# A change to a kernel

A Trainium2 kernel in Tile. Each change is traced through the code before it is run; then its result is given, and at the end why.

## The inputs

The reference program's inputs, by name, type and shape:

~~~text
L0_attn_hidden_states: float32 [8, 256, 256]
L0_attn_Wq: float32 [2048, 256]
L0_attn_Wk: float32 [2048, 256]
L0_attn_Wv: float32 [4096, 256]
L0_attn_Wo: float32 [256, 4096]
L0_attn_Wq_conv: float32 [2048, 128, 4]
L0_attn_bq_conv: float32 [2048]
L0_attn_Wk_conv: float32 [2048, 128, 4]
L0_attn_bk_conv: float32 [2048]
L0_attn_Wg: float32 [16, 256]
L0_attn_bg: float32 [16]
L0_attn_Wb: float32 [16, 256]
L0_attn_bb: float32 [16]
L0_ffn_gate_w: float32 [256, 7]
L0_ffn_expert_bias: float32 [7]
L0_ffn_shared_w1: float32 [1, 256, 256]
L0_ffn_shared_w2: float32 [1, 128, 256]
L0_ffn_routed_w1: float32 [7, 256, 256]
L0_ffn_routed_w2: float32 [7, 128, 256]
L1_attn_w_qkv: float32 [768, 256]
L1_attn_w_swiglu: float32 [2048, 256]
L1_attn_w_out: float32 [256, 1024]
L1_ffn_gate_w: float32 [8, 256]
L1_ffn_w1: float32 [8, 176, 256]
L1_ffn_w2: float32 [8, 176, 256]
L1_ffn_w3: float32 [8, 256, 176]
L1_ffn_sw1: float32 [352, 256]
L1_ffn_sw2: float32 [352, 256]
L1_ffn_sw3: float32 [256, 352]
L2_attn_wq: float32 [256, 256]
L2_attn_bq: float32 [256]
L2_attn_wk: float32 [256, 256]
L2_attn_bk: float32 [256]
L2_attn_wv: float32 [256, 256]
L2_attn_bv: float32 [256]
L2_attn_wo: float32 [256, 256]
L2_attn_bo: float32 [256]
L2_ffn_Wsh_up: float32 [2, 256, 128]
L2_ffn_Wsh_down: float32 [2, 128, 256]
L2_ffn_Wrt_up: float32 [16, 256, 128]
L2_ffn_Wrt_down: float32 [16, 128, 256]
L2_ffn_W_router: float32 [256, 16]
L3_attn_Wq: float32 [16, 256]
L3_attn_Wk: float32 [16, 256]
L3_attn_Wog: float32 [256, 256]
L3_attn_Wig: float32 [256, 256]
L3_attn_g_weight: float32 [256]
L3_ffn_W_router: float32 [8, 256]
L3_ffn_W_sgate: float32 [1, 256]
L3_ffn_Ws_gate_up: float32 [256, 1408]
L3_ffn_Ws_down: float32 [704, 256]
L3_ffn_We_gate_up: float32 [8, 256, 352]
L3_ffn_We_down: float32 [8, 176, 256]
~~~

## The kernel

This version passes the check below. Parts that the changes do not touch are left out, as marked.

~~~python
from contextlib import ExitStack
import numpy as np
import concourse.bass as bass
import concourse.tile as tile
from concourse import mybir
from concourse._compat import with_exitstack
F32 = mybir.dt.float32
I32 = mybir.dt.int32
AF = mybir.ActivationFunctionType
ALU = mybir.AluOpType
AX = mybir.AxisListType
PSUM = bass.MemoryType.PSUM
DRAM = bass.MemoryType.DRAM
P = 128
B, S, D = 8, 256, 256
T = B * S
NT = T // P
NB = T // 512
KD2 = D // P
CAP = T // 7
NEG = -1.0e30
TILES = {e: (2 * T + e * (P - 1)) // P for e in (8, 16)}
def _constants():
    c = {}
    i = np.arange(P)
    eye = np.eye(P, dtype=np.float32)
    c["ident"] = eye
    c["triu"] = (i[:, None] <= i[None, :]).astype(np.float32)
    c["ones"] = np.ones((P, P), np.float32)
    c["maskneg"] = np.where(i[None, :] <= i[:, None], 0.0, NEG).astype(np.float32)
    c["blk"] = ((i[:, None] <= i[None, :]) & (i[:, None] // 32 == i[None, :] // 32)).astype(np.float32)
    z = np.zeros((P, P), np.float32)
    c["dinit"] = np.concatenate([eye, z, eye, eye, z, eye], 1)
    first = (np.arange(2 * S) % 32 == 0).astype(np.float32)
    c["first"] = np.broadcast_to(first, (P, 2 * S))
    c["later"] = np.broadcast_to(1.0 - first, (P, 2 * S))
# ... lines 37 to 43 stand in the diff
        c[f"keep{e}"] = np.broadcast_to(np.tile(np.arange(NT) > 0, e), (P, e * NT))
        c[f"slot{e}"] = np.broadcast_to(np.repeat(np.arange(TILES[e]), e), (P, TILES[e] * e))
    for e in (7, 8, 16):
        c[f"prio{e}"] = np.broadcast_to(np.tile(e - np.arange(e), NT), (P, NT * e))
    at, n = {}, 0
    for k, v in c.items():
        at[k] = (n, n + v.shape[1])
        n += v.shape[1]
    return np.concatenate([np.asarray(v, np.float32) for v in c.values()], 1), at
_CONST, _AT = _constants()
def _kmaj(w):
    return np.ascontiguousarray(w.reshape(KD2, P, -1).transpose(1, 0, 2))
def _up(mats, rows):
    out = np.zeros((P, rows // P, len(mats), KD2, P), np.float32)
    for m, w in enumerate(mats):
        full = np.zeros((D, rows), np.float32)
        full[:, : w.shape[1]] = w
        out[:, :, m] = full.reshape(KD2, P, rows // P, P).transpose(1, 2, 0, 3)
    return out
def _down(w, rows):
    full = np.zeros((rows, D), np.float32)
    full[: w.shape[0]] = w
    return np.ascontiguousarray(full.reshape(rows // P, P, D).transpose(1, 0, 2))
def _experts(mats):
    w = np.concatenate(mats, 2)
    return np.ascontiguousarray(w.reshape(w.shape[0], KD2, P, -1).transpose(2, 0, 1, 3))
def _experts_down(w, n):
    return np.ascontiguousarray(w.reshape(w.shape[0], n, -1, D).transpose(2, 0, 1, 3))
def _cols(w, n):
    return np.ascontiguousarray(w.reshape(n, P).T)
def _layout(i):
    g = {k: np.asarray(v) for k, v in i.items()}
    a = {"x": g["L0_attn_hidden_states"].reshape(T, D), "const": _CONST}
    cat = np.concatenate
    up = cat([g["L0_ffn_routed_w1"], g["L0_ffn_shared_w1"]], 0)
    a["f0_up"] = _up(
        [up[:, :, 128:].transpose(1, 0, 2).reshape(D, 1024), up[:, :, :128].transpose(1, 0, 2).reshape(D, 1024)], 1024
    )
    a["f0_dn"] = _down(cat([g["L0_ffn_routed_w2"], g["L0_ffn_shared_w2"]], 0).reshape(1024, D), 1024)
    a["f0_r"] = _kmaj(g["L0_ffn_gate_w"])
    a["f0_b"] = g["L0_ffn_expert_bias"].reshape(1, 7)
    hk = 16
    for n in "qk":
        a[f"a0_{n}"] = np.ascontiguousarray(g[f"L0_attn_W{n}"].reshape(hk, P, KD2, P).transpose(0, 3, 2, 1))
        a[f"a0_c{n}"] = np.ascontiguousarray(g[f"L0_attn_W{n}_conv"].reshape(hk, P, P, 4).transpose(0, 2, 3, 1))
        a[f"a0_b{n}"] = _cols(g[f"L0_attn_b{n}_conv"], hk)
    a["a0_v"] = np.ascontiguousarray(g["L0_attn_Wv"].reshape(hk, 2, P, D).transpose(0, 2, 1, 3))
    a["a0_o"] = np.ascontiguousarray(g["L0_attn_Wo"].reshape(D, hk, 2, P).transpose(1, 3, 2, 0))
    a["a0_gb"] = _kmaj(cat([g["L0_attn_Wb"], g["L0_attn_Wg"]], 0).T)
    a["a0_bgb"] = cat([g["L0_attn_bb"], g["L0_attn_bg"]]).reshape(32, 1)
    a["f1_eup"] = _experts([g["L1_ffn_w1"].transpose(0, 2, 1), g["L1_ffn_w2"].transpose(0, 2, 1)])
    a["f1_edn"] = _experts_down(g["L1_ffn_w3"].transpose(0, 2, 1), 2)
    a["f1_up"] = _up([g["L1_ffn_sw1"].T, g["L1_ffn_sw2"].T], 384)
    a["f1_dn"] = _down(g["L1_ffn_sw3"].T, 384)
    a["f1_r"] = _kmaj(g["L1_ffn_gate_w"].T)
    a["a1_qkv"] = _kmaj(g["L1_attn_w_qkv"].T)
    sw = g["L1_attn_w_swiglu"]
    a["a1_up"] = _up([sw[1024:].T, sw[:1024].T], 1024)
    a["a1_dn"] = _down(g["L1_attn_w_out"].T, 1024)
# ... lines 103 to 107 left out
    for n in "qkvo":
        a[f"a2_{n}"] = _kmaj(g[f"L2_attn_w{n}"].T)
    for n in "qk":
        a[f"a2_b{n}"] = _cols(g[f"L2_attn_b{n}"], 2)
    for n in "vo":
        a[f"a2_b{n}"] = g[f"L2_attn_b{n}"].reshape(1, D)
# ... lines 114 to 118 left out
    a["f3_r"] = _kmaj(cat([g["L3_ffn_W_router"], g["L3_ffn_W_sgate"]], 0).T)
    for n in "qk":
        w = np.zeros((D, 32), np.float32)
        w[:, :16] = g[f"L3_attn_W{n}"].T
        a[f"a3_{n}"] = _kmaj(w)
    a["a3_og"] = _kmaj(g["L3_attn_Wog"].T)
    a["a3_ig"] = _kmaj(g["L3_attn_Wig"].T)
    a["a3_g"] = g["L3_attn_g_weight"].reshape(1, D)
    return {k: np.ascontiguousarray(v) for k, v in a.items()}
class Net:
    def __init__(self, ctx, tc, io):
        self.tc, self.nc, self.io = tc, tc.nc, io
        nc = self.nc
        self.const = ctx.enter_context(tc.tile_pool(name="const", bufs=1))
        self.flow = ctx.enter_context(tc.tile_pool(name="flow", bufs=1))
        self.small = ctx.enter_context(tc.tile_pool(name="small", bufs=2))
        self.dram = ctx.enter_context(tc.tile_pool(name="dram", bufs=2, space=DRAM))
        self.psum = None
        self.uid = 0
        self.sent = self.dram.tile([max(TILES.values()) * P, D], F32, tag="sent", name="sent", bufs=1)
        self.back = self.dram.tile([max(TILES.values()) * P, D], F32, tag="back", name="back", bufs=1)
        zero = self.const.tile([P, D], F32, tag="zero", name="zero")
        nc.vector.memset(zero, 0.0)
        for s in range(max(TILES.values())):
            nc.gpsimd.dma_start(self.sent[s * P : (s + 1) * P, :], zero)
        self.x = []
        for i in range(NT):
            t = self.flow.tile([P, D], F32, tag=f"x{i}", name=f"x{i}")
            nc.sync.dma_start(t, io["x"][i * P : (i + 1) * P, :])
            self.x.append(t)
        self.c = {}
        for k in ("ident", "prio7", "prio8", "prio16"):
            self.c[k] = self.constant(self.const, k)
    def constant(self, pool, name):
        lo, hi = _AT[name]
        t = pool.tile([P, hi - lo], F32, tag=f"c_{name}", name=f"c_{name}", bufs=1)
        self.nc.sync.dma_start(t, self.io["const"][:, lo:hi])
        return t
    def load(self, pool, name, parts=1):
        src = self.io[name]
        t = pool.tile(list(src.shape), F32, tag=name, name=name, bufs=1)
        n = src.shape[1]
        step = -(-n // parts)
        for lo in range(0, n, step):
            hi = min(n, lo + step)
            self.nc.sync.dma_start(t[:, lo:hi], src[:, lo:hi])
        return t
    def row(self, pool, name):
        src = self.io[name]
        t = pool.tile([P, src.shape[1]], F32, tag=name, name=name, bufs=1)
        self.nc.sync.dma_start(t, src[0, :].partition_broadcast(P))
        return t
    def bank(self, tag, bufs=2):
        return self.psum.tile([P, 512], F32, tag=tag, name=tag, bufs=bufs)
    def rstd(self, out, var, scale, eps):
        nc = self.nc
        nc.vector.tensor_scalar(out, var, scale, eps, ALU.mult, ALU.add)
        nc.scalar.activation(out, out, AF.Sqrt)
        nc.vector.reciprocal(out, out)
    def to_columns(self, tiles, j):
        nc = self.nc
        hT = self.flow.tile([P, KD2, 512], F32, tag=f"hT{j}", name=f"hT{j}")
        for k in range(KD2):
            ps = self.bank("t")
            for q in range(4):
                nc.tensor.transpose(ps[:, q * P : (q + 1) * P], tiles[q][:, k * P : (k + 1) * P], self.c["ident"])
            (nc.vector.tensor_copy if k == 0 else nc.scalar.copy)(hT[:, k, :], ps)
        return hT
    def normed(self, keep=None):
        nc = self.nc
        out = []
        for j in range(NB):
# ... lines 191 to 195 left out
            rs = self.small.tile([P, 4], F32, tag="rs", name="rs")
# ... lines 197 to 213 left out
        ps = self.bank("t")
# ... lines 215 to 261 left out
        for lo in range(0, n * NT, P):
            r = min(P, n * NT - lo)
            ps = self.bank("t")
            nc.tensor.transpose(ps[:r, :P], w[:, lo : lo + r], self.c["ident"])
# ... lines 266 to 270 left out
        d = self.dram.tile([n * NT, P], F32, tag="wt", name="wt")
        for lo, r, t in rows:
            self.nc.sync.dma_start(d[lo : lo + r, :], t[:r, :])
        return d.rearrange("(e i) t -> e (i t)", i=NT)
    def route(self, pool, lg, e, const):
# ... lines 276 to 280 left out
        wt = pool.tile([P, 2, NT], F32, tag="r_wt", name="r_wt", bufs=1)
# ... lines 282 to 297 left out
        total, before = self.bank("t"), self.bank("t")
        nc.tensor.matmul(total[:, : NT * e], lhsT=const["ones"], rhs=flat, start=True, stop=True)
# ... lines 300 to 310 left out
        nc.vector.tensor_tensor_scan(end, const["ones"][:, :e], tiles, 0.0, ALU.mult, ALU.add)
        add = pool.tile([P, e, NT], F32, tag="r_add", name="r_add", bufs=1)
# ... lines 313 to 315 left out
        at = pool.tile([P, e, NT], F32, tag="r_at", name="r_at", bufs=1)
# ... lines 317 to 342 left out
    def experts(self, pool, rows, hT, lg, e, w, n, width, func, const, shared):
        nc, tc = self.nc, self.tc
        slot, wt, which = self.route(pool, lg, e, const)
# ... lines 346 to 365 left out
        got, hs, mids, acts, whiches = {}, {}, {}, {}, {}
# ... lines 367 to 373 left out
        def turn(s):
            ps = self.bank("t")
            for k in range(KD2):
                nc.tensor.transpose(ps[:, k * P : (k + 1) * P], got[s][:, k * P : (k + 1) * P], self.c["ident"])
            t = pool.tile([P, KD2, P], F32, tag="hs", name="hs", bufs=3)
            nc.vector.tensor_copy(t, ps[:, : KD2 * P].rearrange("p (k t) -> p k t", k=KD2))
            hs[s] = t
        def expert_of(s):
            if s % 8 == 0:
                q = min(8, nt - s)
                _, values = nc.values_load_multi_w_load_instructions(
# ... lines 385 to 393 left out
        def first(s):
            x = expert_of(s)
            ps = self.bank("up", 4)
            ncol = up.shape[3]
            for k in range(KD2):
                nc.tensor.matmul(
                    ps[:, :ncol], lhsT=hs[s][:, k, :], rhs=up[:, bass.ds(x, 1), k, :], start=(k == 0), stop=(k == KD2 - 1)
                )
            mid = pool.tile([P, width], F32, tag="emid", name="emid", bufs=3)
            if two:
                act = pool.tile([P, width], F32, tag="eact", name="eact", bufs=3)
                nc.scalar.activation(act, ps[:, :width], func)
                nc.vector.tensor_tensor(mid, act, ps[:, width:ncol], ALU.mult)
            else:
                nc.scalar.activation(mid, ps[:, :width], func)
            mids[s] = mid
# ... lines 410 to 412 left out
                nc.tensor.transpose(ps[:r, c * P : (c + 1) * P], mids[s][:, c * r : (c + 1) * r], self.c["ident"])
# ... lines 414 to 416 left out
        def second(s):
            x = whiches[s]
            y = self.bank("y")
            for c in range(parts):
                nc.tensor.matmul(
                    y[:, :D], lhsT=acts[s][:, c, :], rhs=dn[:, bass.ds(x, 1), c, :], start=(c == 0), stop=(c == parts - 1)
                )
            t = pool.tile([P, D], F32, tag="res", name="res", bufs=4)
            nc.vector.tensor_copy(t, y[:, :D])
            nc.sync.dma_start(back[s * P : (s + 1) * P, :], t)
# ... lines 427 to 449 left out
    def glu(self, pool, hT, up, dn, func, weights=None, scale=1.0):
        for j in range(NB):
            self.glu_block(pool, hT[j], j, up, dn, func, weights, scale)
    def glu_block(self, pool, hT, j, up, dn, func, weights, scale, gate=None):
        nc = self.nc
        nch, nm = up.shape[1], up.shape[2]
# ... lines 456 to 477 left out
        for q in range(4):
# ... lines 479 to 484 left out
            by = scale if gate is None else gate[:, i : i + 1]
            nc.vector.scalar_tensor_tensor(self.x[i], y[:, :D], by, self.x[i], ALU.mult, ALU.add)
def _moe_rows(d, e, width, shared=None):
    def of(c):
        out, lo = [], 0
        while lo < P:
# ... lines 491 to 495 left out
            hi = min(P, (n + 1) * width - c * P)
            out.append((lo, hi, d[n, :]))
            lo = hi
        return out
    return of
def ffn0(net, w, fill=None):
    nc, tc = net.nc, net.tc
    with tc.tile_pool(name="f0", bufs=2, reuse_waits="tile") as pool:
        hT = net.normed()
        E, R = 7, 7 * NT
# ... lines 506 to 511 left out
        sc = net.rows_of(pool, score.rearrange("p e i -> p (e i)"), E)[0][2][:R, :]
# ... lines 513 to 539 left out
        before = pool.tile([R, 1], F32, tag="before_n", name="before_n", bufs=1)
        nc.vector.tensor_copy(before, total(n_equal, "before"))
# ... lines 542 to 546 left out
        wt = pool.tile([R, P], F32, tag="wt_sb", name="wt_sb", bufs=1)
# ... lines 548 to 550 left out
class ValueOut:
    HK = 16
    def __init__(self, net, keep, pool):
        self.net, self.pool = net, pool
        self.vo = keep.tile([P, self.HK, KD2, D], F32, tag="vo", name="vo", bufs=1)
        self.at = 0
        self.ws = {}
# ... lines 558 to 573 left out
        ps = self.net.bank("up", 4)
# ... lines 575 to 586 left out
def attn0(net, vo):
    nc, tc = net.nc, net.tc
    HK = 16
    with tc.tile_pool(name="a0", bufs=2, reuse_waits="tile") as pool:
        hT = net.normed()
# ... lines 592 to 594 left out
        bias = {n: net.load(pool, f"a0_b{n}") for n in "qk"}
# ... lines 596 to 609 left out
        ps = net.bank("t")
        for i in range(NT):
            nc.tensor.transpose(ps[:, i * 32 : (i + 1) * 32], gb[:, i * P : (i + 1) * P], net.c["ident"][:32, :32])
# ... lines 613 to 619 left out
        def scores(cols, decay):
            atts = []
            for b in range(2):
                o = b * 256
                ps = net.bank("t")
                kT, qT = cols["k"], cols["q"]
                nc.tensor.matmul(ps[:, 0:256], lhsT=kT[:, o : o + 128], rhs=qT[:, o : o + 256], start=True, stop=True)
                nc.tensor.matmul(
                    ps[:, 256:384], lhsT=kT[:, o + 128 : o + 256], rhs=qT[:, o + 128 : o + 256], start=True, stop=True
                )
                att = pool.tile([P, 384], F32, tag="att", name="att", bufs=4)
                nc.vector.tensor_tensor(att, ps[:, :384], decay[:, b * 384 : (b + 1) * 384], ALU.mult)
                atts.append(att)
            return atts
# ... lines 634 to 645 left out
        before = None
        for h in range(HK):
            ws = {}
            for n in ("q", "k", "cq", "ck"):
                src = net.io[f"a0_{n}"]
                t = pool.tile(list(src.shape[1:]), F32, tag=f"w{n}", name=f"w{n}")
                nc.sync.dma_start(t, src[h])
                ws[n] = t
            for j in range(NB):
# ... lines 655 to 657 left out
                nc.vector.tensor_tensor_scan(decay, dbc, dinit, 0.0, ALU.mult, ALU.add)
                padded = {}
                for n in "qk":
                    ps = net.bank("up", 4)
                    for k in range(KD2):
                        nc.tensor.matmul(
                            ps, lhsT=ws[n][:, k, :], rhs=hT[j][:, k, :], start=(k == 0), stop=(k == KD2 - 1)
                        )
                    pad = pads[2 * ((h * NB + j) % 2) + (n == "k")]
                    nc.scalar.copy(pad[:, :, 3:259], ps.rearrange("p (b t) -> p b t", b=2))
                    padded[n] = pad
                if before:
                    atts = scores(*before[2:4])
                v = pool.tile([P, 4, 256], F32, tag="v", name="v")
                for half in range(2):
                    ps = net.bank("up", 4)
                    for u in range(2):
                        q = 2 * half + u
                        for k in range(KD2):
                            nc.tensor.matmul(
                                ps[:, u * 256 : (u + 1) * 256],
                                lhsT=hT[j][:, k, q * P : (q + 1) * P],
# ... lines 680 to 683 left out
                    nc.scalar.copy(v[:, 2 * half : 2 * half + 2, :], ps.rearrange("p (u v) -> p u v", u=2))
                if before:
                    outputs(*before[:2], atts, before[4])
                cols = {}
                for n in "qk":
                    pc = net.bank("up", 4)
# ... lines 690 to 697 left out
                    t = pool.tile([P, 512], F32, tag=f"{n}T", name=f"{n}T")
                    nc.scalar.activation(t, pc, AF.Silu, bias=bias[n][:, h : h + 1])
                    cols[n] = t
                before = (h, j, cols, decay, v)
        outputs(*before[:2], scores(*before[2:4]), before[4])
def sparse(net, w, n, e, width, func, gated=False):
    nc = net.nc
    with (
        net.tc.tile_pool(name=n, bufs=2, reuse_waits="tile") as pool,
        net.tc.tile_pool(name=f"{n}k", bufs=1, reuse_waits="tile") as keep,
    ):
        const = {k: net.constant(keep, k) for k in ("ones", "below", "steps", f"keep{e}", f"slot{e}")}
        rows = net.normed(keep)
        hT = [net.to_columns(rows[j], j) for j in range(NB)]
        lg = net.logits(pool, hT, w[f"{n}_r"])
        gate = None
        if gated:
            gate = keep.tile([P, NT], F32, tag="sgate", name="sgate")
            nc.scalar.activation(gate, lg[:, :, e], AF.Sigmoid)
            nc.vector.tensor_scalar(gate, gate, 0.5, None, ALU.mult)
        def shared(j):
            net.glu_block(pool, hT[j], j, w[f"{n}_up"], w[f"{n}_dn"], func, None, 0.5, gate)
        net.experts(pool, [t for r in rows for t in r], hT, lg[:, :, :e], e, w, n, width, func, const, shared)
def ffn1(net, w):
    sparse(net, w, "f1", 8, 176, AF.Silu)
def attn1(net):
    nc, tc = net.nc, net.tc
    EPS = 1.1920929e-07
    with tc.tile_pool(name="a1", bufs=2, reuse_waits="tile") as pool:
        wqkv = net.load(pool, "a1_qkv", parts=2)
        up = net.load(pool, "a1_up", parts=4)
        dn = net.load(pool, "a1_dn", parts=2)
        triu = net.constant(pool, "triu")
        ones = net.constant(pool, "ones")
        with tc.tile_pool(name="a1k", bufs=1, reuse_waits="tile") as keep:
            rows = net.normed(keep)
            qkv, rr = [], []
            for j in range(NB):
                ss = pool.tile([P, 4], F32, tag="ss", name="ss")
                scaled = []
                for q in range(4):
                    h, x = rows[j][q], net.x[4 * j + q]
                    nc.gpsimd.tensor_tensor(x, x, h, ALU.add)
                    junk = pool.tile([P, D], F32, tag="junk", name="junk")
                    nc.scalar.activation(junk, h, AF.Square, accum_out=ss[:, q : q + 1])
                net.rstd(ss, ss, 1.0 / D, EPS)
                for q in range(4):
                    h = pool.tile([P, D], F32, tag="hr", name="hr", bufs=5)
                    nc.vector.tensor_scalar(h, rows[j][q], ss[:, q : q + 1], None, ALU.mult)
                    scaled.append(h)
                hT = net.to_columns(scaled, j)
                r = keep.tile([P, 8], F32, tag=f"r{j}", name=f"r{j}")
                for q in range(4):
                    t = keep.tile([P, 768], F32, tag=f"qkv{4 * j + q}", name=f"qkv{4 * j + q}")
                    for lo, hi in ((0, 512), (512, 768)):
                        ps = net.bank("up", 4)
                        for k in range(KD2):
                            nc.tensor.matmul(
                                ps[:, : hi - lo],
                                lhsT=hT[:, k, q * P : (q + 1) * P],
                                rhs=wqkv[:, k, lo:hi],
                                start=(k == 0),
                                stop=(k == KD2 - 1),
                            )
                        nc.vector.tensor_copy(t[:, lo:hi], ps[:, : hi - lo])
                    for n in range(2):
                        junk = pool.tile([P, D], F32, tag="junk", name="junk")
                        nc.scalar.activation(
                            junk, t[:, n * D : (n + 1) * D], AF.Square, accum_out=r[:, 4 * n + q : 4 * n + q + 1]
                        )
                    qkv.append(t)
                net.rstd(r, r, 1.0 / D, EPS)
                nc.vector.tensor_scalar(r[:, 0:4], r[:, 0:4], -1.0, None, ALU.mult)
                rr.append(r)
            yT = []
            for j in range(NB):
                outs = []
                last = None
                for q in range(4):
                    i = 4 * j + q
                    t, r = qkv[i], rr[j]
                    w = pool.tile([P, 2, D], F32, tag="w", name="w", bufs=3)
                    nc.scalar.activation(w[:, 1, :], t[:, D : 2 * D], AF.Exp, scale=r[:, 4 + q : 5 + q])
                    eq = pool.tile([P, D], F32, tag="eq", name="eq")
                    nc.scalar.activation(eq, t[:, 0:D], AF.Exp, scale=r[:, q : q + 1])
                    nc.gpsimd.tensor_tensor(w[:, 0, :], w[:, 1, :], t[:, 2 * D :], ALU.mult)
                    cum = net.bank("up", 4)
                    wf = w.rearrange("p a d -> p (a d)")
                    if i % 2:
                        nc.tensor.matmul(cum, lhsT=ones, rhs=last, start=True, stop=False)
                    nc.tensor.matmul(cum, lhsT=triu, rhs=wf, start=(i % 2 == 0), stop=True)
                    last = wf
                    nc.vector.tensor_scalar(eq, eq, 1.0, None, ALU.add)
                    nc.vector.scalar_tensor_tensor(eq, cum[:, D:], 1e-6, eq, ALU.add, ALU.mult)
                    nc.vector.reciprocal(eq, eq)
                    y = pool.tile([P, D], F32, tag="yv", name="yv", bufs=5)
                    nc.vector.tensor_tensor(y, cum[:, :D], eq, ALU.mult)
                    outs.append(y)
                yT.append(net.to_columns(outs, j))
        with tc.tile_pool(name="a1g", bufs=2, reuse_waits="tile") as mids:
# ... lines 798 to 932 stand in the diff
    nc, tc = net.nc, net.tc
    CH = 32
    NC = S // CH
    with (
        tc.tile_pool(name="a3", bufs=2, reuse_waits="tile") as pool,
        tc.tile_pool(name="a3k", bufs=1, reuse_waits="tile") as keep,
    ):
        wq, wk = net.load(keep, "a3_q"), net.load(keep, "a3_k")
        wog, wig = net.load(keep, "a3_og"), net.load(keep, "a3_ig")
        gw = net.row(keep, "a3_g")
        blk = net.constant(keep, "blk")
        first, later = net.constant(keep, "first"), net.constant(keep, "later")
        rows = net.normed(keep)
        hT = [net.to_columns(rows[j], j) for j in range(NB)]
        full = [P, 2, S]
        q = keep.tile(full, F32, tag="q", name="q")
        k = keep.tile(full, F32, tag="k", name="k")
        for g in range(2):
            for dst, wt in ((q, wq), (k, wk)):
                ps = net.bank("up", 4)
                for r in range(4):
                    b = 4 * g + r
                    for kk in range(KD2):
                        nc.tensor.matmul(
                            ps[32 * r : 32 * r + 32, :S],
                            lhsT=wt[:, kk, :],
                            rhs=hT[b // 2][:, kk, (b % 2) * S : (b % 2 + 1) * S],
                            start=(kk == 0),
                            stop=(kk == KD2 - 1),
                        )
                nc.scalar.activation(dst[:, g, :], ps[:, :S], AF.Silu if dst is q else AF.Sigmoid)
        flat = "p g t -> p (g t)"
        a = keep.tile(full, F32, tag="a", name="a")
        nc.scalar.activation(a, k, AF.Sigmoid, scale=-1.0)
        a1 = keep.tile(full, F32, tag="a1", name="a1")
        nc.gpsimd.tensor_tensor(a1.rearrange(flat), a.rearrange(flat), first, ALU.mult)
        nc.vector.tensor_tensor(a.rearrange(flat), a.rearrange(flat), later, ALU.mult)
        pr = keep.tile(full, F32, tag="pr", name="pr")
        nc.vector.tensor_tensor_scan(
            pr.rearrange(flat), a.rearrange(flat), a1.rearrange(flat), 0.0, ALU.mult, ALU.add
        )
        nc.vector.scalar_tensor_tensor(q, q, 0.25, pr, ALU.mult, ALU.mult)
        inv = a1
        nc.vector.reciprocal(inv, pr)
        nc.vector.tensor_tensor(k, k, inv, ALU.mult)
        ku = a
        chunks = "p g (c t) -> p (g c) t"
        nc.vector.tensor_tensor(
            ku.rearrange(chunks, t=CH),
            k.rearrange(chunks, t=CH),
            pr.rearrange(chunks, t=CH)[:, :, CH - 1 : CH].to_broadcast([P, 2 * NC, CH]),
# ... lines 984 to 986 left out
        for g in range(2):
            for u in range(2):
                ps = net.bank("t")
                nc.tensor.transpose(ps[:, :P], ku[:, g, u * P : (u + 1) * P], net.c["ident"])
                t = keep.tile([P, P], F32, tag=f"kuT{g}{u}", name=f"kuT{g}{u}")
                nc.vector.tensor_copy(t, ps[:, :P])
                kuT[g, u] = t
        def tile_of(b, u):
            return rows[b // 2][2 * (b % 2) + u]
        state = {}
        zero = keep.tile([P, D], F32, tag="zero", name="zero")
        nc.gpsimd.memset(zero, 0.0)
        for g in range(2):
            state[g, 0] = zero
            for c in range(NC - 1):
                u, rc = c // 4, slice(32 * (c % 4), 32 * (c % 4) + 32)
                ps = net.bank("up", 4)
                for r in range(4):
                    rs = slice(32 * r, 32 * r + 32)
                    nc.tensor.matmul(
                        ps[rs, :D], lhsT=kuT[g, u][rc, rs], rhs=tile_of(4 * g + r, u)[rc, :], start=True, stop=True
                    )
                s = keep.tile([P, D], F32, tag=f"s{g}{c}", name=f"s{g}{c}")
                if c == 0:
                    nc.vector.tensor_copy(s, ps[:, :D])
                else:
                    end = pr[:, g, c * CH + CH - 1 : c * CH + CH]
                    nc.vector.scalar_tensor_tensor(s, state[g, c], end, ps[:, :D], ALU.mult, ALU.add)
                state[g, c + 1] = s
        o = keep.tile([P, NT, D], F32, tag="o", name="o")
        ss = keep.tile([P, NT], F32, tag="ss", name="ss")
        for b in range(B):
            g, r = b // 4, b % 4
            rs = slice(32 * r, 32 * r + 32)
            ps = net.bank("t")
            for u in range(2):
                us = slice(u * P, (u + 1) * P)
                nc.tensor.matmul(ps[:, us], lhsT=k[rs, g, us], rhs=q[rs, g, us], start=True, stop=True)
            att = pool.tile([P, 2, P], F32, tag="att", name="att")
            nc.vector.tensor_tensor(
                att, ps[:, :S].rearrange("p (u t) -> p u t", u=2), blk.unsqueeze(1).to_broadcast([P, 2, P]), ALU.mult
            )
            for u in range(2):
                i = 2 * b + u
                po = net.bank("y")
                nc.tensor.matmul(po[:, :D], lhsT=att[:, u, :], rhs=tile_of(b, u), start=True, stop=False)
                for c in range(4 * u, 4 * u + 4):
                    nc.tensor.matmul(
                        po[32 * (c % 4) : 32 * (c % 4) + 32, :D],
                        lhsT=q[rs, g, c * CH : (c + 1) * CH],
                        rhs=state[g, c][rs, :],
# ... lines 1038 to 1040 left out
                nc.vector.tensor_copy(o[:, i, :], po[:, :D])
                junk = pool.tile([P, D], F32, tag="junk", name="junk")
                nc.scalar.activation(junk, o[:, i, :], AF.Square, accum_out=ss[:, i : i + 1])
        net.rstd(ss, ss, 1.0 / D, 1e-5)
        for i in range(NT):
            tp = net.bank("t")
            for kk in range(KD2):
                nc.tensor.transpose(tp[:, kk * P : (kk + 1) * P], o[:, i, kk * P : (kk + 1) * P], net.c["ident"])
            oT = pool.tile([P, 256], F32, tag="oT", name="oT")
            nc.scalar.copy(oT, tp[:, :256])
            go = net.bank("up", 4)
            for kk in range(KD2):
                nc.tensor.matmul(go[:, :D], lhsT=oT[:, kk * P : (kk + 1) * P], rhs=wog[:, kk, :], start=(kk == 0), stop=False)
            for kk in range(KD2):
                nc.tensor.matmul(
                    go[:, :D],
                    lhsT=hT[i // 4][:, kk, (i % 4) * P : (i % 4 + 1) * P],
# ... lines 1058 to 1066 left out
            nc.gpsimd.tensor_tensor(net.x[i], net.x[i], rm, ALU.add)
FFNS, ATTNS = (ffn0, ffn1, ffn2, ffn3), (attn0, attn1, attn2, attn3)
@with_exitstack
def kernel_body(ctx: ExitStack, tc: tile.TileContext, io, out: bass.AP):
    nc = tc.nc
    net = Net(ctx, tc, io)
    for layer in range(4):
        with tc.tile_pool(name=f"l{layer}", bufs=1, reuse_waits="tile") as pool:
            n = f"f{layer}"
            w = {f"{n}_r": net.load(pool, f"{n}_r")}
            if layer == 0:
                w["f0_b"] = net.row(pool, "f0_b")
# ... lines 1079 to 1085 left out
            with ExitStack() as fused:
                for step in range(3):
                    with tc.tile_pool(name="psum", bufs=2, space=PSUM, reuse_waits="tile") as net.psum:
                        if layer == 0 and step < 2:
                            if step == 0:
                                keep = fused.enter_context(tc.tile_pool(name="a0v", bufs=1, reuse_waits="tile"))
# ... lines 1092 to 1102 left out
def kernel(**inputs):
# ... lines 1104 to 1107 left out
    arrays, io = {}, {}
    for name, a in _layout(inputs).items():
        arrays[f"in_{name}_dram"] = a
        io[name] = nc.dram_tensor(f"in_{name}_dram", a.shape, mybir.dt.from_np(a.dtype), kind="ExternalInput").ap()
# ... lines 1112 to 1116 left out
~~~

## The check

Each version is built for the chip and then run in the instruction-level simulator with its race detector on. The run must end, and the outputs must be finite and agree with the reference within bounds. A version can fail by a data race, a semaphore race, a deadlock, NaN or inf, wrong values, a read of memory that it has not written, or a refusal by the build. The simulator fills memory that was never written with NaN and refuses most reads of bytes that still belong to an earlier tile. Tile gives a tile its slot at its first write; tiles of one tag take their slots in the order in which the code first writes them, while other ready work may be reordered; a deadlock over slots is found when the kernel is built. The race detector takes semaphore waits and drains, with what follows from them, as order. Queue order serves between TensorE's matmuls and transposes, except in the row-tile case below; on another engine it does not order a compute instruction's write after an earlier compute instruction's read, whatever the distance. It also counts as data races, when nothing orders them, two engines on one PSUM bank and 32-partition quadrant, reads included; two matmuls from different row tiles of one tiling mode into one bank and quadrant; and two Pool instructions in which different Q7 cores both read or both write the same 16 partitions, the cores being counted from each operand's start partition. A wait on an engine's compute instruction covers its earlier compute instructions. Most reads of SBUF or PSUM bytes last written under another tensor's name are refused, padding included.

## Change 1, to the kernel above

~~~diff
--- before.py
+++ after.py
@@ -37,7 +37,6 @@
     same = (i[:, None] // NT == i[None, :] // NT).astype(np.float32)
     c["same"] = same
     c["before"] = same * (i[:, None] < i[None, :])
-    c["qmask"] = np.where((i[:, None] // 8) % 4 == np.arange(4)[None, :], 1.0 / np.sqrt(np.float32(8)), 0.0)
     c["below"] = (i[:, None] < i[None, :]).astype(np.float32)
     c["steps"] = np.broadcast_to(128.0 * np.arange(16), (P, 16))
     for e in (8, 16):
@@ -798,135 +797,245 @@
             net.glu(mids, yT, up, dn, AF.Silu)
 def ffn2(net, w):
     sparse(net, w, "f2", 16, P, AF.Gelu)
+class HeadTiles:
+    NH, HD, NC, NA = 32, 8, 4, 12
+    LAG = 7
+    V = HD + 1
+    def __init__(self, net, pool, keep):
+        self.net, self.nc, self.pool = net, net.nc, pool
+        nc = self.nc
+        self.maskneg = net.constant(keep, "maskneg")
+        lo, hi = _AT["ones"]
+        one = net.io["const"][0:8, lo:hi].unsqueeze(1).to_broadcast([8, 2 * self.NC, P])
+        self.sets = []
+        for n in range(2):
+            t = {}
+            for k, shape in (
+                ("qs", [P, self.NC, S]),
+                ("ks", [P, self.NC, S]),
+                ("qm", [P, self.NC, 2, S]),
+                ("km", [P, self.NC, 2, S]),
+            ):
+                t[k] = keep.tile(shape, F32, tag=f"{k}{n}", name=f"{k}{n}")
+                nc.gpsimd.memset(t[k], 0.0)
+            nc.sync.dma_start(t["ks"].rearrange("r c (h t) -> r (c h) t", h=2)[8:P:16], one)
+            self.sets.append(t)
+        self.qd = net.dram.tile([256, T], F32, tag="qd", name="qd", bufs=1)
+        self.kd = net.dram.tile([256, T], F32, tag="kd", name="kd", bufs=1)
+        self.v = []
+        for i in range(NT):
+            t = keep.tile([P, 32 * self.V + 32], F32, tag=f"v{i}", name=f"v{i}")
+            nc.gpsimd.memset(t, 1.0)
+            self.v.append(t)
+        self.p0, self.p1, self.mx, self.o = {}, {}, {}, {}
+    def load(self, b):
+        t = self.sets[b % 2]
+        for src, whole, masked in ((self.qd, "qs", "qm"), (self.kd, "ks", "km")):
+            by = src.rearrange("(c p g r) t -> p g r c t", c=self.NC, p=2, g=4)
+            for p in range(2):
+                for g in range(4):
+                    lo = 32 * g + 16 * p
+                    piece = by[p, g][:, :, b * S : (b + 1) * S]
+                    self.nc.sync.dma_start(t[whole][lo : lo + 8], piece)
+                    self.nc.sync.dma_start(t[masked][lo : lo + 8, :, p, :], piece)
+    def first(self, unit, r):
+        nc = self.nc
+        b, ch = divmod(unit, 2)
+        t = self.sets[b % 2]
+        if r == 0:
+            self.mx[unit] = self.pool.tile([P, 2, 2, 2, 4], F32, tag="mx", name="mx", bufs=3)
+        mx = self.mx[unit]
+        ps = self.net.bank("a", 3)
+        g = r % 4
+        rows = slice(32 * g, 32 * g + 32)
+        if r < 8:
+            n, cc = 2, r // 4
+            c = 2 * ch + cc
+            nc.tensor.matmul(ps, lhsT=t["qs"][rows, c, P:S], rhs=t["km"][rows, c], start=True, stop=True)
+            by = ps.rearrange("q (p k) -> q p k", p=2)
+            diag = by[:, :, P:S]
+            out = mx[:, 1, cc, :, g]
+        else:
+            n = 4
+            for cc in range(2):
+                nc.tensor.matmul(
+                    ps[:, cc * S : (cc + 1) * S],
+                    lhsT=t["qs"][rows, 2 * ch + cc, 0:P],
+                    rhs=t["km"][rows, 2 * ch + cc, :, 0:P],
+                    start=True,
+                    stop=True,
+                )
+            by = ps.rearrange("q (p k) -> q p k", p=4)
+            diag = by
+            out = mx[:, 0, :, :, g].rearrange("q c p -> q (c p)")
+        nc.vector.tensor_tensor(diag, diag, self.maskneg.unsqueeze(1).to_broadcast([P, n, P]), ALU.add)
+        nc.vector.tensor_reduce(out, by, AX.X, ALU.max, negate=True)
+    def turn(self, unit):
+        nc = self.nc
+        b, ch = divmod(unit, 2)
+        t = self.sets[b % 2]
+        mx = self.mx.pop(unit).rearrange("q u c p g -> q u (c p g)")
+        ps = self.net.bank("t")
+        for u in range(2):
+            nc.tensor.transpose(ps[:16, u * P : (u + 1) * P], mx[:, u, :], self.net.c["ident"])
+        nm = self.pool.tile([16, S], F32, tag="nm", name="nm", bufs=3)
+        nc.scalar.copy(nm, ps[:16, :S])
+        for cc in range(2):
+            for p in range(2):
+                n = 8 * cc + 4 * p
+                nc.sync.dma_start(t["qm"][16 * p + 8 : P : 32, 2 * ch + cc, p, :], nm[n : n + 4, :])
+    def second(self, unit, r):
+        nc = self.nc
+        b, ch = divmod(unit, 2)
+        t = self.sets[b % 2]
+        ps = self.net.bank("b")
+        g = r % 4
+        rows = slice(32 * g, 32 * g + 32)
+        if r < 4:
+            for cc in range(2):
+                nc.tensor.matmul(
+                    ps[:, cc * S : (cc + 1) * S],
+                    lhsT=t["ks"][rows, 2 * ch + cc, P:S],
+                    rhs=t["qm"][rows, 2 * ch + cc, :, P:S],
+                    start=True,
+                    stop=True,
+                )
+            e = self.pool.tile([P, 4, P], F32, tag="p1", name="p1", bufs=7)
+            nc.scalar.activation(e.rearrange("k n q -> k (n q)"), ps, AF.Exp)
+            self.causal(e, 4)
+            self.p1[unit, g] = e
+        else:
+            cc = r // 4 - 1
+            c = 2 * ch + cc
+            nc.tensor.matmul(ps, lhsT=t["ks"][rows, c, 0:P], rhs=t["qm"][rows, c], start=True, stop=True)
+            e = self.pool.tile([P, 2, S], F32, tag="p0", name="p0", bufs=9)
+            nc.scalar.activation(e.rearrange("k p q -> k (p q)"), ps, AF.Exp)
+            d = e[:, :, 0:P]
+            self.causal(d, 2)
+            self.p0[unit, cc, g] = e
+    def causal(self, e, n):
+        self.nc.gpsimd.affine_select(
+            out=e, in_=e, pattern=[[0, n], [1, P]], compare_op=ALU.is_ge, fill=0.0, base=0, channel_multiplier=-1
+        )
+    def values(self, unit, cc):
+        nc = self.nc
+        b, ch = divmod(unit, 2)
+        c = 2 * ch + cc
+        po = self.net.bank("o", 1).rearrange("r (p q) -> r p q", p=2)
+        for p in range(2):
+            for half in range(2):
+                for g in range(4):
+                    h = 8 * c + 4 * p + g
+                    lhsT = self.v[2 * b + half][:, h * self.V : h * self.V + 32]
+                    rows = slice(32 * g, 32 * g + 32)
+                    if half == 0:
+                        nc.tensor.matmul(po[rows, p, :], lhsT=lhsT, rhs=self.p0[unit, cc, g][:, p, :], start=True, stop=False)
+                    else:
+                        nc.tensor.matmul(
+                            po[rows, p, P:S], lhsT=lhsT, rhs=self.p1[unit, g][:, 2 * cc + p, :], start=False, stop=True
+                        )
+        oc = self.pool.tile([P, 2, S], F32, tag="oc", name="oc")
+        nc.scalar.copy(oc, po)
+        return oc
+    def divide(self, unit, cc, oc):
+        nc = self.nc
+        b, ch = divmod(unit, 2)
+        c = 2 * ch + cc
+        ps = self.net.bank("t")
+        for u in range(2):
+            for p in range(2):
+                n = 2 * u + p
+                nc.tensor.transpose(ps[:, n * P : (n + 1) * P], oc[:, p, u * P : (u + 1) * P], self.net.c["ident"])
+        if c == 0:
+            self.o[b] = self.pool.tile([P, 2, self.NC, 64], F32, tag="o", name="o")
+        by = ps.rearrange("q (n d) -> q n d", d=32)
+        rs = self.pool.tile([P, 16], F32, tag="rs2", name="rs2")
+        nc.vector.reciprocal(rs, by[:, :, self.HD])
+        for u in range(2):
+            nc.vector.tensor_tensor(
+                self.o[b][:, u, c, :].rearrange("q (n d) -> q n d", d=self.HD),
+                by[:, 8 * u : 8 * u + 8, 0 : self.HD],
+                rs[:, 8 * u : 8 * u + 8].unsqueeze(2).to_broadcast([P, 8, self.HD]),
+                ALU.mult,
+            )
+    def finish(self, b, wo, bo):
+        nc, net = self.nc, self.net
+        o = self.o.pop(b)
+        tp = net.bank("t")
+        for u in range(2):
+            of = o[:, u].rearrange("q c n -> q (c n)")
+            for k in range(KD2):
+                n = 2 * u + k
+                nc.tensor.transpose(tp[:, n * P : (n + 1) * P], of[:, k * P : (k + 1) * P], net.c["ident"])
+        oT = self.pool.tile([P, 2, KD2, P], F32, tag="oT", name="oT")
+        nc.scalar.copy(oT.rearrange("r u k q -> r (u k q)"), tp)
+        y = net.bank("t").rearrange("q (u d) -> q u d", u=2)
+        for u in range(2):
+            i = 2 * b + u
+            for k in range(KD2):
+                nc.tensor.matmul(y[:, u, :], lhsT=oT[:, u, k, :], rhs=wo[:, k, :], start=(k == 0), stop=(k == 1))
+            nc.gpsimd.tensor_tensor(net.x[i], net.x[i], bo, ALU.add)
+            nc.vector.tensor_tensor(net.x[i], y[:, u, :], net.x[i], ALU.add)
 def attn2(net):
     nc, tc = net.nc, net.tc
-    NH, HD = 32, 8
-    with tc.tile_pool(name="a2", bufs=2, reuse_waits="tile") as pool:
+    with (
+        tc.tile_pool(name="a2", bufs=2, reuse_waits="tile") as pool,
+        tc.tile_pool(name="a2k", bufs=1, reuse_waits="tile") as keep,
+    ):
+        ht = HeadTiles(net, pool, keep)
+        wt = {n: net.load(keep, f"a2_{n}") for n in "qkvo"}
+        bias = {n: net.load(keep, f"a2_b{n}") for n in "qk"}
+        bv, bo = net.row(keep, "a2_bv"), net.row(keep, "a2_bo")
         hT = net.normed()
-        wt = {n: net.load(pool, f"a2_{n}") for n in "qkvo"}
-        bq, bk = net.load(pool, "a2_bq"), net.load(pool, "a2_bk")
-        bv, bo = net.row(pool, "a2_bv"), net.row(pool, "a2_bo")
-        qmask = net.constant(pool, "qmask")
-        maskneg = net.constant(pool, "maskneg")
+        scale = {"q": 1.0 / float(np.sqrt(np.float32(ht.HD))), "k": 1.0}
         for j in range(NB):
-            qx = pool.tile([P, 2, 4, 512], F32, tag="qx", name="qx")
-            kT = pool.tile([P, 2, 512], F32, tag="kT", name="kT")
-            for c in range(2):
-                cs = slice(c * P, (c + 1) * P)
-                ps = net.bank("y")
+            for n, d in (("q", ht.qd), ("k", ht.kd)):
+                for c in range(KD2):
+                    cs = slice(c * P, (c + 1) * P)
+                    ps = net.bank("a" if n == "q" else "b", 3 if n == "q" else 2)
+                    for k in range(KD2):
+                        nc.tensor.matmul(ps, lhsT=wt[n][:, k, cs], rhs=hT[j][:, k, :], start=(k == 0), stop=(k == KD2 - 1))
+                    t = pool.tile([P, 512], F32, tag="qk", name="qk")
+                    nc.vector.tensor_scalar(t, ps, bias[n][:, c : c + 1], scale[n], ALU.add, ALU.mult)
+                    nc.sync.dma_start(d[cs, j * 512 : (j + 1) * 512], t)
+            if j == 0:
+                ht.load(0)
+            for q in range(4):
+                i = 4 * j + q
+                ps = net.bank("t")
                 for k in range(KD2):
                     nc.tensor.matmul(
-                        ps, lhsT=wt["q"][:, k, cs], rhs=hT[j][:, k, :], start=(k == 0), stop=(k == KD2 - 1)
+                        ps[:, :D], lhsT=hT[j][:, k, q * P : (q + 1) * P], rhs=wt["v"][:, k, :], start=(k == 0), stop=(k == KD2 - 1)
                     )
-                for n in range(4):
-                    nc.vector.tensor_scalar(
-                        qx[:, c, n, :], ps, bq[:, c : c + 1], qmask[:, n : n + 1], ALU.add, ALU.mult
-                    )
-                ps = net.bank("y")
-                for k in range(KD2):
-                    nc.tensor.matmul(
-                        ps, lhsT=wt["k"][:, k, cs], rhs=hT[j][:, k, :], start=(k == 0), stop=(k == KD2 - 1)
-                    )
-                nc.scalar.activation(kT[:, c, :], ps, AF.Identity, bias=bk[:, c : c + 1])
-            v = pool.tile([P, 4, D], F32, tag="v", name="v")
-            for q in range(4):
-                ps = net.bank("y")
-                for k in range(KD2):
-                    nc.tensor.matmul(
-                        ps[:, :D],
-                        lhsT=hT[j][:, k, q * P : (q + 1) * P],
-                        rhs=wt["v"][:, k, :],
-                        start=(k == 0),
-                        stop=(k == KD2 - 1),
-                    )
-                nc.vector.tensor_tensor(v[:, q, :], ps[:, :D], bv, ALU.add)
-            def scores(b, u, c, r, sums):
-                t0, ns = b * 256 + u * P, (u + 1) * P
-                g = slice(32 * r, 32 * r + 32)
-                h0 = 16 * c + 4 * r
-                ps = net.psum.tile([P, 4, 256], F32, tag="sc", name="sc", bufs=2)
-                for n in range(4):
-                    nc.tensor.matmul(
-                        ps[:, n, :ns],
-                        lhsT=qx[g, c, n, t0 : t0 + P],
-                        rhs=kT[g, c, b * 256 : b * 256 + ns],
-                        start=True,
-                        stop=True,
-                    )
-                diag = ps[:, :, ns - P : ns]
-                nc.vector.tensor_tensor(diag, diag, maskneg.unsqueeze(1).to_broadcast([P, 4, P]), ALU.add)
-                mx = pool.tile([P, 4], F32, tag="mx", name="mx", bufs=3)
-                nc.vector.tensor_reduce(mx, ps[:, :, :ns], AX.X, ALU.max, negate=True)
-                pt = pool.tile([P, 4, 256], F32, tag="pt", name="pt", bufs=3)
-                for n in range(4):
-                    nc.scalar.activation(
-                        pt[:, n, :ns],
-                        ps[:, n, :ns],
-                        AF.Exp,
-                        bias=mx[:, n : n + 1],
-                        accum_out=sums[:, h0 + n : h0 + n + 1],
-                    )
-                return pt
-            def values(b, u, c, r, pt, po):
-                h0 = 16 * c + 4 * r
-                pT = []
-                for sb in range(u + 1):
-                    tp = net.bank("t")
-                    for n in range(4):
-                        nc.tensor.transpose(
-                            tp[:, n * P : (n + 1) * P], pt[:, n, sb * P : (sb + 1) * P], net.c["ident"]
-                        )
-                    t = pool.tile([P, 512], F32, tag="pT", name="pT", bufs=4)
-                    nc.vector.tensor_copy(t, tp)
-                    pT.append(t)
-                for n in range(4):
-                    hs = slice((h0 + n) * HD, (h0 + n + 1) * HD)
-                    for sb in range(u + 1):
-                        nc.tensor.matmul(
-                            po[:, hs],
-                            lhsT=pT[sb][:, n * P : (n + 1) * P],
-                            rhs=v[:, 2 * b + sb, hs],
-                            start=(sb == 0),
-                            stop=(sb == u),
-                        )
-            def finish(b, u, sums, po):
-                i = 4 * j + 2 * b + u
-                nc.vector.reciprocal(sums, sums)
-                o = pool.tile([P, NH, HD], F32, tag="o", name="o")
+                v = ht.v[i][:, : ht.NH * ht.V].rearrange("t (h d) -> t h d", d=ht.V)[:, :, : ht.HD]
                 nc.vector.tensor_tensor(
-                    o,
-                    po[:, :D].rearrange("p (h d) -> p h d", d=HD),
-                    sums.unsqueeze(2).to_broadcast([P, NH, HD]),
-                    ALU.mult,
+                    v,
+                    ps[:, :D].rearrange("t (h d) -> t h d", d=ht.HD),
+                    bv.rearrange("t (h d) -> t h d", d=ht.HD),
+                    ALU.add,
                 )
-                of = o.rearrange("p h d -> p (h d)")
-                tp = net.bank("t")
-                for k in range(KD2):
-                    nc.tensor.transpose(tp[:, k * P : (k + 1) * P], of[:, k * P : (k + 1) * P], net.c["ident"])
-                oT = pool.tile([P, 256], F32, tag="oT", name="oT")
-                nc.scalar.copy(oT, tp[:, :256])
-                y = net.bank("y")
-                for k in range(KD2):
-                    nc.tensor.matmul(
-                        y[:, :D], lhsT=oT[:, k * P : (k + 1) * P], rhs=wt["o"][:, k, :], start=(k == 0), stop=(k == 1)
-                    )
-                nc.gpsimd.tensor_tensor(net.x[i], net.x[i], bo, ALU.add)
-                nc.vector.tensor_tensor(net.x[i], y[:, :D], net.x[i], ALU.add)
-            before = None
-            for b in range(2):
-                for u in range(2):
-                    sums = pool.tile([P, NH], F32, tag="sums", name="sums")
-                    po = net.bank("y")
-                    for c in range(2):
-                        for r in range(4):
-                            pt = scores(b, u, c, r, sums)
-                            if before:
-                                values(*before[0])
-                                if before[1]:
-                                    finish(*before[1])
-                            before = (b, u, c, r, pt, po), (b, u, sums, po) if c == 1 and r == 3 else None
-            values(*before[0])
-            finish(*before[1])
+        na, units = ht.NA, 2 * B
+        due = []
+        for t in range(units * na + na + ht.LAG + 8):
+            if t < units * na:
+                if t % (2 * na) == 2 * na - 3 and t // (2 * na) + 1 < B:
+                    ht.load(t // (2 * na) + 1)
+                ht.first(*divmod(t, na))
+            if t % na == 2 and 0 < t // na <= units:
+                ht.turn(t // na - 1)
+            for at, what in [x for x in due if x[0] == t]:
+                what()
+            s = t - na - ht.LAG
+            if 0 <= s < units * na:
+                unit, r = divmod(s, na)
+                ht.second(unit, r)
+                if r in (7, 11):
+                    def later(unit=unit, cc=r // 4 - 1, t=t):
+                        oc = ht.values(unit, cc)
+                        due.append((t + 4, lambda: ht.divide(unit, cc, oc)))
+                        if unit % 2 and cc:
+                            due.append((t + 6, lambda: ht.finish(unit // 2, wt["o"], bo)))
+                    due.append((t + 3, later))
 def ffn3(net, w):
     sparse(net, w, "f3", 8, 176, AF.Silu, gated=True)
 def attn3(net):
~~~

### Trace

**Step 1, the hunks in order.**
- `_constants` loses `qmask`; `at` is rebuilt from the dict, so offsets shift together.
- New `HeadTiles`: SBUF sets `qs`, `ks`, `qm`, `km` (two each), sixteen `v` tiles, DRAM tiles `qd` and `kd`; rotating tags `mx` 3, `nm` 3, `p1` 7, `p0` 9, and `oc`, `o`, `rs2`, `oT` 2 each.
- PSUM tags: `a` 3, `b` 2, `t` 2, `o` 1.
- `attn2` becomes a projection loop and a staggered loop over `t`, with `due`.

**Step 2, PSUM space and removed names.** 3 + 2 + 2 + 1 = 8 banks of 2 KiB. The old code used `y` 2, `t` 2 and `sc` 2 × 2 banks, also 8. The printed user of `qmask` was the old `attn2`, which is replaced.

**Step 3, head layout.** `(c p g r)` with c=4, p=2, g=4 leaves r=8, so head = 8c+4p+g. Destination rows are `lo = 32 * g + 16 * p`, eight of them; source `piece`, cut from `by[p, g]`, is [8, 4, 256], as is `t[whole][lo : lo + 8]`. `qm` and `km` take the same piece at index p only. The rest stays zero from `nc.gpsimd.memset(t[k], 0.0)`, so each head sees only its own eight products.

**Step 4, are the ones and maximum rows right?** `[8:P:16]` names rows 8, 24, ..., 120: eight, against `one` of [8, 8, 128]. `turn` writes rows `16 * p + 8 : P : 32`: for p=1 these are 24, 56, 88, 120, from `nm[n : n + 4]` with n=8cc+4p, the order (c p g) of `mx`. For p=0, `qm` row 24 is zero, so only row 8 adds -max. `qs` and `km` hold zero there, so `first` is unaffected. These strides are on dim 0 of DMAs, so the later-dim partition trap does not apply.

**Step 5, `first` by hand.** At r=0, g=0, cc=0, the product is 128 queries by 512 = (p, 256 keys); `diag` takes keys 128 to 255, and the reduction gives [128, 2] into `mx[:, 1, 0, :, 0]`. At r=5, cc=1, g=1. At r=11, g=3, two matmuls fill 256 columns each, and four maxima go to `mx[:, 0, :, :, 3]`, whose c and p strides 8 and 4 merge. All 32 entries are written before `turn` reads them. The DVE add takes one PSUM input and one SBUF input, which is legal.

**Step 6, row tiles in one bank?** K=32 matmuls start at 32g and write all 128 partitions. Within one `ps`, every matmul uses the same `rows`. A later g in the same slot follows a reader on another engine (the DVE reduction for `a`, the ScalarE Exp for `b`), on which the reused slot depends. No two unordered row tiles meet.

**Step 7, accumulation in `values`.** The Trainium skill's PSUM page says that a first matmul clears the bits of its whole bank in the quadrants written. For p=0, half 0 starts columns 0 to 255 of quadrant g and half 1 adds to 128 to 255; only then does p=1 start and clear. The finished p=0 data stays. K is 128 throughout and the four g are column tiles, so no row tile changes. Columns 0 to 127 never get `stop=True` of their own; that page says that flag has no observable effect on hardware.

**Step 8, the `v` windows.** Head 31 reads columns 279 to 310 of 320. The memset gives 1.0 and the projection overwrites eight of each nine columns, so output row 8 of each block is the sum. The other rows are finite and unused. After `divide`, n=8u+4p+g matches `o[b][:, u, c, :]`, giving column 8·head+d for `wo`.

**Step 9, causality.** `affine_select` keeps q − k ≥ 0 with k on the partition, in SBUF. Keys 0–127 with queries 128–255 are rightly left whole. Exp runs before the selection; a forbidden score would have to exceed the row maximum by about 88 to overflow, and nothing printed suggests such inputs.

**Step 10, the timetable.** `first(unit)` occupies t=12u to 12u+11, `turn` comes at 12u+14, `second` at 12u+19 to 12u+30. `load(b+1)` comes at t=24b+21, into the set of batch b−1, whose last `second` was at 24b+18. First trip: t=21 loads batch 1, t=24 uses it. Middle: b=3, t=93, after 90. Last: b=6, t=165. `due` binds `t` when `later` is defined, so the divide comes at +4, one trip after values at +3. The last `second` is at t=210, finish at 216, and the range ends at 218.

**Step 11, slots.** `values(u,0)` precedes `second(u,10)`: six `p0` are live against 9. `values(u,1)` precedes `second(u+1,2)`: four old `p1` plus two new, against 7. Two `mx` overlap against 3. `oc` never needs more than 2, and `o` lives until finish, with at most two batches held. Each other PSUM tile is consumed in its own call, except `finish`, whose `tp` is copied before `y` is used. No cycle over slots appears.

**Step 12, DRAM order.** `qd` and `kd` columns 0–511 are written in code before `ht.load(0)`; both are tracked tiles, so Tile supplies the semaphore, the completion wait the skill's DMA page demands. Batch 7 is read after j=3 wrote columns 1536–2047.

**Step 13, SBUF space.** Per partition, keep is 49152 + 20480 + 8192 + 2048 + 512 + about 64 = 80448. Rotating tags total 384 + 3072 + 14336 + 18432 + 4096 + 4096 + 128 + 4096 + 4096 = 52736. With flow (`x` 16384, `hT` 16384) and the shared constants of 3520, this is 169472, against about 212992. The rest must hold the layer's weights and the temporaries of `normed`. Some of these shapes are left out (lines 103 to 107, 191 to 195, 197 to 213, 1079 to 1085), so the total cannot be formed. This is the main open point for a build refusal.

**Step 14, other engines.** Pool instructions all start at partition 0, so their core mappings agree. DVE SBUF inputs also start in quadrant 0. In `finish`, reads of `y[:, 0]` against writes of `y[:, 1]` share a bank in one tensor, which Tile serializes.

**Step 15, weighing.** No fault was found in indices, banks, slots or order. The riskiest new access is the strided write of `qm` maximum rows read by `second`; `t["qm"][16 * p + 8 : P : 32, 2 * ch + cc, p, :]` names exactly rows 8 or 24 of each block and is a tracked write, issued five trips earlier. The forecast is a pass, with SBUF space as the remaining doubt.

Verdict before the run: it passes the check (chance of passing: 77 in 100).

### Result

The version produced NaN or inf.

~~~text
NonfiniteError: dt.float32@b_13981_set:[[512, 128], [1, 512]]_acted has 1 nonfinite elements, 0.00152587890625%
~~~

## Trying a fix

The message reports one nonfinite element in the result of an activation on a `b` bank, one of 128 × 512. In `attn2` the ScalarE reader of those banks is `nc.scalar.activation(..., ps, AF.Exp)` in `second`. The row of ones in `ks` times the negated maximum in `qm` subtracts a maximum that `first` took over allowed keys only. An allowed score therefore ends near or below zero, but a key after its query has no such bound, and above about 88 Exp overflows. `self.causal` selects only afterwards. Step 9 named this overflow and dismissed it. The added order Exp, then selection, set it off; the old code masked before Exp. The repair has to bound forbidden scores before both Exp calls, without altering allowed ones. A minimum in PSUM needs no new SBUF tile; Pool cannot select there.

~~~diff
--- before.py
+++ after.py
@@ -902,4 +902,5 @@
                 )
             e = self.pool.tile([P, 4, P], F32, tag="p1", name="p1", bufs=7)
+            nc.vector.tensor_scalar(ps, ps, 64.0, None, ALU.min)
             nc.scalar.activation(e.rearrange("k n q -> k (n q)"), ps, AF.Exp)
             self.causal(e, 4)
@@ -910,4 +911,6 @@
             nc.tensor.matmul(ps, lhsT=t["ks"][rows, c, 0:P], rhs=t["qm"][rows, c], start=True, stop=True)
             e = self.pool.tile([P, 2, S], F32, tag="p0", name="p0", bufs=9)
+            low = ps.rearrange("k (p q) -> k p q", p=2)[:, :, 0:P]
+            nc.vector.tensor_scalar(low, low, 64.0, None, ALU.min)
             nc.scalar.activation(e.rearrange("k p q -> k (p q)"), ps, AF.Exp)
             d = e[:, :, 0:P]
~~~

Every diagonal block is held to at most 64 before Exp, so its result stays near 6e27 at most and `affine_select` replaces the forbidden ones by zero. Allowed scores lie near or below zero and do not change. The columns left alone have only allowed pairs. No bank or SBUF byte is added, and Tile orders TensorE, VectorE and ScalarE on the tile. A wrong value or race that the early stop hid remains the main risk. Chance of passing: 82 in 100.

The patched version passed the check.

The run bears out that an unbounded exponent before Exp set off the stop. The minimum at 64 really bounds it, so the patch removes the overflow that the message reports; it was not run on a chip. It keeps the transposed scores and `affine_select`, and gives up the direct hand-over from TensorE to ScalarE: VectorE now stands between them in every `second`. Neither clamp was tried alone. A transposed mask added to `ps` there should also serve, but it was not tried.

## Why change 1 failed

The deciding rule is that every value Exp computes has to be finite, including those discarded later. It is the check's, shown by the message. Before the change, `scores` added `maskneg` into the very `ps` that both the reduction and Exp read, which protected these lines.

On a chip (not run) `affine_select` with `fill=0.0` should replace the inf before `values` reads it, so likely only the checker objects.

The trace in hindsight. Step 9 met the exact place and closed it wrongly with "and nothing printed suggests such inputs". No printed line bounds the scores, so an absence of evidence served as the closing line. What could be read is that `scores`, removed by the diff, masked `diag` before Exp, while `causal` acts on `e`: the change had dropped a protection.

Step 15's "No fault was found" then ranked the `qm` row write and the SBUF sum as the remaining doubts and left the exponent out. The patched version leaves both untouched and passes. The counts of steps 10, 11 and 13 hold on recount: the last load at 165 against 162, six live `p0` against 9, 169472 bytes.

To carry over. When a softmax is rewritten so that masking follows Exp, check that the subtracted maximum covers every element Exp still computes. If it covers only the allowed ones, look for a mask or clamp before Exp rather than trusting the inputs.
